# A change to a kernel

A Trainium2 kernel in raw Bass. Each change is traced through the code before it is run; then its result is given, and at the end why.

## The inputs

From the reference program:

~~~python
kernel_name = 'mk_prb_d2_jaxref_r4_3af6a5'
~~~

The reference program's inputs, by name, type and shape:

~~~text
L0_attn_idx: float32 [1, 4096, 256]
L0_attn_n1_w: float32 [256]
L0_attn_n1_b: float32 [256]
L0_attn_Wxg: float32 [256, 1024]
L0_attn_Wdin: float32 [256, 128]
L0_attn_n2_w: float32 [128]
L0_attn_n2_b: float32 [128]
L0_attn_LR: float32 [128]
L0_attn_LI: float32 [128]
L0_attn_CR: float32 [128, 128]
L0_attn_CI: float32 [128, 128]
L0_attn_D: float32 [128]
L0_attn_Wgate: float32 [128, 1024]
L0_attn_Wout: float32 [1024, 256]
L0_attn_bout: float32 [256]
L0_ffn_wqkv: float32 [2, 256, 1536]
L0_ffn_q_scale: float32 [2, 64]
L0_ffn_k_scale: float32 [2, 64]
L0_ffn_wo: float32 [2, 512, 256]
L0_ffn_ln_g: float32 [2, 256]
L0_ffn_ln_b: float32 [2, 256]
L0_ffn_w1: float32 [2, 256, 1364]
L0_ffn_b1: float32 [2, 1364]
L0_ffn_w2: float32 [2, 682, 256]
L0_ffn_b2: float32 [2, 256]
L1_attn_Wk: float32 [256, 256]
L1_attn_Wr: float32 [256, 256]
L1_attn_Wo: float32 [256, 256]
L1_attn_time_decay: float32 [256]
L1_attn_time_first: float32 [256]
L1_ffn_weight: float32 [256, 256]
L1_ffn_disha: float32 [64, 256]
~~~

## The kernel

This version passes the check below. Parts that the changes do not touch are left out, as marked.

~~~python
from contextlib import ExitStack
import numpy as np
import concourse.bass as bass
import concourse.mybir as mybir
F32 = mybir.dt.float32
BF16 = mybir.dt.bfloat16
I32 = mybir.dt.int32
ALU = mybir.AluOpType
ACT = mybir.ActivationFunctionType
AX = mybir.AxisListType.X
P = 128
TOKENS = 4096
DIM = 256
KT = DIM // P
TILES = TOKENS // P
CHUNK = 512
CHUNKS = TOKENS // CHUNK
SUB = CHUNK // P
# ... lines 19 to 21 left out
HEADS = 8
HEAD = 64
PAIRS = HEADS // 2
INNER = HEADS * HEAD
WINDOW = 128
# ... lines 27 to 36 left out
HI, LO = 0, 1
# ... lines 38 to 59 left out
    def __init__(self, sem, per_turn, credit=0):
        self.sem, self.per_turn, self.credit = sem, per_turn, credit
    def at(self, turn, k=None, back=0):
        k = self.per_turn if k is None else k
        return turn * self.per_turn + (self.credit + k - back * self.per_turn)
def product_of_parts(nc, out, w, x, start, stop):
    nc.tensor.matmul(out, w(HI), x(HI), start=start, stop=False)
    nc.tensor.matmul(out, w(LO), x(HI), start=False, stop=False)
    return nc.tensor.matmul(out, w(HI), x(LO), start=False, stop=stop)
def dss_and_windows_and_decay(nc, a, out):
    ctx = ExitStack()
    with ctx:
        def sem(name):
            return ctx.enter_context(nc.semaphore(name))
        def keep(name, shape, dt=F32):
            return ctx.enter_context(nc.sbuf_tensor(name, shape, dt))
        m = {}
        for engine in ("sp", "dve", "act", "pool"):
            m[engine + "_turn"] = sem(engine + "_turn")
        m["ps"] = ctx.enter_context(nc.psum_tensor("banks", [P, 8, 512], F32))
        m["XT"] = keep("XT", [P, KT, TOKENS])
        m["ACC"] = keep("ACC", [P, KT, TOKENS])
        m["ident"] = keep("ident", [P, P])
        m["mirror"] = keep("mirror", [P, P])
        m["layer_parts"] = keep("layer_parts", [P, 2, LAYER_WEIGHTS], BF16)
        m["next_layer"] = nc.dram_tensor("next_layer", [P, 2, LAYER_WEIGHTS], BF16).ap()
        with ExitStack() as stage:
            def sb(name, shape, dt=F32):
                m[name] = stage.enter_context(nc.sbuf_tensor(name, shape, dt))
            sb("U", [P, TILES, P])
            sb("gate_parts", [P, 2, GATE_WEIGHTS], BF16)
            sb("Wdin", [P, KT, P])
            sb("cols", [P, 16])
            sb("n2", [P, 2, P])
            sb("Cr", [P, P])
# ... lines 95 to 106 left out
def stage_tables(nc, a, m, sem):
    C1, C2, C3 = rows_of_turn()
    with ExitStack() as ctx:
        def sb(name, shape, dt=F32):
            return ctx.enter_context(nc.sbuf_tensor(name, shape, dt))
# ... lines 112 to 125 left out
        ps = m["ps"]
# ... lines 127 to 159 left out
        def _(act):
# ... lines 161 to 164 left out
            nc.scalar.activation(mag[:, :], steps[:, :], ACT.Exp, scale=lam[:, 0:1]).then_inc(waves, 1)
# ... lines 166 to 287 left out
        def sb(name, shape, dt=F32):
            return ctx.enter_context(nc.sbuf_tensor(name, shape, dt))
# ... lines 290 to 295 left out
        ps, col, U, XT, ACC = m["ps"], m["cols"], m["U"], m["XT"], m["ACC"]
# ... lines 297 to 426 left out
            def keep(c, s):
                pool.wait_ge(evicted.sem, evicted.at(c, 2))
                g.tensor_copy(ACC[:, :, bass.ds(c * CHUNK, CHUNK)], xl[:, s, :, :]).then_inc(xl_kept.sem, 1)
# ... lines 430 to 442 left out
def stage_lags(nc, a, m, sem):
    with ExitStack() as ctx:
# ... lines 445 to 451 left out
        hankel = ctx.enter_context(nc.sbuf_tensor("hankel", [P, 2, LAG_GROUP, P], F32))
        ps, U, Y1 = m["ps"], m["U"], m["Y1"]
# ... lines 454 to 526 left out
def stage_mix(nc, a, m, sem):
    with ExitStack() as ctx:
        def sb(name, shape, dt=F32):
            return ctx.enter_context(nc.sbuf_tensor(name, shape, dt))
# ... lines 531 to 541 left out
        at = KT * HID
# ... lines 543 to 545 left out
        ps, col, U, Y1, S, E, XT, ACC = (m[k] for k in ("ps", "cols", "U", "Y1", "S", "E", "XT", "ACC"))
# ... lines 547 to 567 left out
        def _(pe):
            mm = nc.tensor.matmul
            def states_in(c):
                if not isinstance(c, int) or c > 0:
                    pe.wait_ge(z_ready.sem, z_ready.at(c, back=1))
                for r in range(2):
                    mm(ps[:, r, :], E[:, r, :], U[:, bass.ds(c * SUB, SUB), :], start=True, stop=True).then_inc(z_in.sem, 1)
            def outputs(c):
# ... lines 576 to 580 left out
                for q in range(SUB):
# ... lines 582 to 584 left out
                    last = mm(o, Y1s[:, q, :], m["mirror"][:, :], start=False, stop=True)
                last.then_inc(y_done.sem, 1)
            def gate(c):
                pe.wait_ge(d_ready.sem, d_ready.at(c))
                pe.wait_ge(x_lo.sem, x_lo.at(c))
                for j in range(HIDT):
# ... lines 591 to 594 left out
                    for kt in range(KT):
                        last = product_of_parts(nc, ps[:, 3 + j % 2, :], lambda r: Wxg[:, r, kt, cols],
                                                lambda r: x_parts[:, r, kt, :], start=(kt == 0), stop=(kt == KT - 1))
                    last.then_inc(xg_done.sem, 1)
                    product_of_parts(nc, ps[:, 5 + j % 2, :], lambda r: Wgate[:, r, cols], lambda r: d_parts[:, r, :],
                                     start=True, stop=True).then_inc(g_done.sem, 1)
                for ot in range(KT):
                    o = ps[:, 7 if ot == 0 else 3, :]
                    for j in range(HIDT):
                        pe.wait_ge(hg_lo.sem, hg_lo.at(c, j + 1))
                        last = product_of_parts(nc, o, lambda r: Wout[:, r, j, ot * P:(ot + 1) * P],
                                                lambda r: hg_parts[:, r, j, :], start=(j == 0), stop=(j == HIDT - 1))
                    last.then_inc(out_done.sem, 1)
# ... lines 608 to 711 left out
        def _(pool):
# ... lines 713 to 732 left out
            def turn(c, more):
                for j in range(HIDT):
                    split_gated(c, j)
                    if more and j == SUB:
                        states(c + 1)
                if more:
                    split_x(c + 1)
            split_x(0)
            states(0)
            with pool.Fori(0, CHUNKS - 1) as c:
                turn(c, True)
            turn(CHUNKS - 1, False)
def stage_windows(nc, a, m, sem):
# ... lines 746 to 751 stand in the diff
        def signal(name, per_turn, credit=0):
            return Signal(sem("wn_" + name), per_turn, credit)
        ps, XT = m["ps"], m["XT"]
        parts = m["layer_parts"]
        to_wo = KT * 3 * INNER
        to_w1 = to_wo + PAIRS * DIM
        to_w2 = to_w1 + KT * 2 * FF
        wqkv = parts[:, :, 0:to_wo].rearrange("p r (k n) -> p r k n", k=KT)
# ... lines 760 to 768 left out
        rotate = sb("rotate", [P, P])
        pairs = sb("pairs", [P, 2, P])
# ... lines 771 to 774 left out
        qz = sb("qz", [P, PAIRS, 2, CHUNK])
        kT = sb("kT", [P, PAIRS, WINDOW + CHUNK])
        V = sb("V", [P, 1 + SUB, INNER])
# ... lines 778 to 780 left out
        squares = norm_work[:, KT:2 * KT, :]
        normed = oT[:, :, 0:KT, :]
        rs = sb("rs", [P, CHUNK])
        wide = sb("wide", [P, 2 * DEEP, CHUNK])
        hh = wide[:, 0:FFT, :].bitcast(BF16).rearrange("p j (r t) -> p r j t", r=2)
        masked = wide[:, 0:DEEP, :].rearrange("p s (e j) -> p s e j", e=2)
        probsT_flat = wide[:, DEEP:2 * DEEP, :]
        probsT = probsT_flat.rearrange("p s (e b j) -> p s e b j", e=2, b=2)
        probs = norm_work[:, :, :].rearrange("p s (e j) -> p s e j", e=2)
        raw = sb("raw", [P, 2, CHUNK])
        ge = raw
        raw2 = sb("raw2", [P, 2, CHUNK])
        hidden = raw2
# ... lines 794 to 796 left out
        top = sb("top", [P, DEEP, 2])
        neg_top = sb("neg_top", [P, DEEP, 2])
# ... lines 799 to 803 left out
        wqkv_in = Signal(sem("wn_wqkv_in"), 16 * 2, credit=16)
        wo_in = Signal(sem("wn_wo_in"), 16, credit=16)
        ffn_in = Signal(sem("wn_ffn_in"), 16 * 2, credit=16)
# ... lines 807 to 814 left out
        shift_ready = signal("shift_ready", 3)
        first_mask = signal("first_mask", 1)
        carried = signal("carried", 2)
        v_done = signal("v_done", SUB)
        v_ready = signal("v_ready", SUB)
        qk_done = signal("qk_done", 2 * PAIRS)
        raw_ready = signal("raw_ready", 2 * PAIRS)
        raw2_ready = signal("raw2_ready", 2 * PAIRS)
        rot_done = signal("rot_done", 2 * PAIRS)
        ss_done = signal("ss_done", 2 * PAIRS)
        rk_ready = signal("rk_ready", 2 * 2 * PAIRS)
        cos_ready = signal("cos_ready", 2 * PAIRS)
        sin_ready = signal("sin_ready", 2 * PAIRS)
        roped = signal("roped", 2 * PAIRS)
        unit_ready = signal("unit_ready", 3 * PAIRS)
        s_done = signal("s_done", UNITS)
        s_masked = signal("s_masked", 3 * UNITS)
# ... lines 832 to 859 left out
        def earlier(eng, signal, turn, k=None, back=1):
            if signal.credit or not isinstance(turn, int) or turn >= back:
                eng.wait_ge(signal.sem, signal.at(turn, k, back))
        def now(eng, signal, turn, k=None):
            eng.wait_ge(signal.sem, signal.at(turn, k))
        def units(j):
            return 2 * j if j <= PAIRS else PAIRS + j
        def probs_turned(eng, turn, u):
            now(eng, pt_odd if u % 2 else pt_even, turn, u // 2 + 1)
        block = ctx.enter_context(nc.Block())
        @block.sync
        def _(sp):
            def load(dst, src, signal_sem):
                sp.dma_start(dst, src).then_inc(signal_sem, 16)
            def load_parts(first, end, signal_sem):
                load(parts[:, :, first:end], m["next_layer"][:, :, first:end], signal_sem)
            def load_rope(turn, chunk):
                for r in range(4):
                    load(rope[32 * r:32 * r + 32, :, :],
                         a["rope"][:, :, bass.ds(chunk * CHUNK, CHUNK)].rearrange("f r t -> r f t"), rope_in.sem)
# ... lines 880 to 883 left out
            load(qk_cols[:, :], a["layer_cols"][0, :, 0:2], wqkv_in.sem)
# ... lines 885 to 891 left out
            load(ff_cols[:, :], a["layer_cols"][0, :, 2:20], ffn_in.sem)
# ... lines 893 to 895 left out
            sp.wait_ge(qk_done.sem, qk_done.at(CHUNKS - 1))
            sp.wait_ge(raw_ready.sem, raw_ready.at(CHUNKS - 1))
            sp.wait_ge(v_done.sem, v_done.at(CHUNKS - 1))
            load_parts(0, to_wo, wqkv_in.sem)
            load(qk_cols[:, :], a["layer_cols"][1, :, 0:2], wqkv_in.sem)
# ... lines 901 to 905 left out
            load_parts(to_w1, LAYER_WEIGHTS, ffn_in.sem)
            load(ff_cols[:, :], a["layer_cols"][1, :, 2:20], ffn_in.sem)
            with sp.Fori(CHUNKS + 1, TURNS) as n:
# ... lines 909 to 911 left out
        def _(pe):
            mm, turn_over = nc.tensor.matmul, nc.tensor.transpose
# ... lines 914 to 967 stand in the diff
                    if u >= 2:
                        probs_turned(pe, n, u - 2)
                    for e in range(2):
                        for b in range(2):
                            at = (2 * e + b) * P
                            last = turn_over(ps[:, 4 + u % 2, at:at + P], probs[:, u % (DEEP + 1), e, b * P:(b + 1) * P],
                                             m["ident"][:, :])
                    last.then_inc(pt_done.sem, 1)
                def weigh_values(u):
# ... lines 977 to 982 left out
                    for e in range(2):
                        h = 2 * p + e
                        for b in range(2):
                            last = mm(ps[e * HEAD:(e + 1) * HEAD, 6 + w % 2, p * P:(p + 1) * P],
                                      V[:, w + b, h * HEAD:(h + 1) * HEAD], probsT[:, u % DEEP, e, b, :],
# ... lines 988 to 999 stand in the diff
                for ot in range(KT):
                    for p in range(PAIRS):
                        last = product_of_parts(nc, ps[:, 7 - ot, :], lambda r: wo[:, r, p, ot * P:(ot + 1) * P],
                                                lambda r: oT[:, r, p, :], start=(p == 0), stop=(p == PAIRS - 1))
# ... lines 1004 to 1009 stand in the diff
                now(pe, squares_ready, n)
                mm(ps[:, 1, :], mean_of[:, :], squares[:, 0, :], start=True, stop=False)
                mm(ps[:, 1, :], mean_of[:, :], squares[:, 1, :], start=False, stop=True).then_inc(var_done.sem, 1)
            def feed_forward(n, layer, next_made):
                now(pe, normed_ready, n)
                pe.wait_ge(ffn_in.sem, layer)
                for j in range(FFT):
                    rows = P if j < FFT - 1 else FF_LAST
# ... lines 1018 to 1026 stand in the diff
                            last = product_of_parts(nc, ps[0:rows, bank, :], lambda r: w1[:, r, kt, at:at + rows],
                                                    lambda r: normed[:, r, kt, :], start=(kt == 0), stop=(kt == KT - 1))
                        last.then_inc(done.sem, 1)
                if next_made is not None:
                    now(pe, rk_ready, next_made)
                for j in range(FFT):
                    rows = P if j < FFT - 1 else FF_LAST
                    now(pe, hh_hi, n, j + 1)
                    for ot in range(KT):
# ... lines 1036 to 1041 stand in the diff
                        now(pe, hh_lo, n, j + 1)
                        last = mm(ps[:, 6 + ot, :], w2[0:rows, HI, j, ot * P:(ot + 1) * P], hh[0:rows, LO, j, :],
# ... lines 1044 to 1061 stand in the diff
            with pe.Fori(CHUNKS, TURNS - 1) as n:
                turn(n, 1, 1)
            turn(TURNS - 1, 1, None)
        @block.vector
        def _(dve):
            v = nc.vector
            def shift(n, chunk, layer):
                if layer == 1:
                    now(dve, x_out, n - CHUNKS)
                if not isinstance(n, int) or n > 0:
                    now(dve, qk_done, n - 1)
                    now(dve, v_done, n - 1)
                v.tensor_scalar(shifted[:, :, 1, 0:1], shifted[:, :, 1, CHUNK:CHUNK + 1], starts[:, 0, bass.ds(n, 1)], None,
                                ALU.mult).then_inc(shift_ready.sem, 1)
                now(dve, shift_ready, n, 1)
                x = XT[:, :, bass.ds(chunk * CHUNK, CHUNK)]
                v.tensor_copy(shifted[:, HI, :, 1:CHUNK + 1], x).then_inc(shift_ready.sem, 1)
                now(dve, shift_ready, n, 2)
                v.tensor_tensor(shifted[:, LO, :, 1:CHUNK + 1], x, shifted[:, HI, :, 1:CHUNK + 1], ALU.subtract)\
                    .then_inc(shift_ready.sem, 1)
            def rope_tile(n, j):
# ... lines 1083 to 1089 left out
                v.tensor_tensor(with_sin[:, j % 2, :], ps[:, 4 + j % 2, :], rope[:, 1 if j < PAIRS else 3, :], ALU.mult)\
                    .then_inc(sin_ready.sem, 1)
            def scale_unit(n, j):
                now(dve, roped, n, j + 1)
                now(dve, rk_ready, n, 2 * j + 2)
                if j < PAIRS:
                    for e in range(2):
                        rows = slice(e * HEAD, (e + 1) * HEAD)
                        v.scalar_tensor_tensor(qz[rows, j, e, :], rk[rows, j % 2, :], QK_SCALE * INV_NORM_MAX,
                                               with_cos[rows, j % 2, :], ALU.min, ALU.mult).then_inc(unit_ready.sem, 1)
# ... lines 1100 to 1106 stand in the diff
                    if j < 2 * PAIRS:
# ... lines 1108 to 1113 stand in the diff
                                ALU.min).then_inc(first_mask.sem, 1)
                now(dve, first_mask, n)
                def mask_and_top(u):
                    w, p = divmod(u, PAIRS)
                    now(dve, s_done, n, u + 1)
                    if u >= DEEP:
                        now(dve, p_ready, n, 2 * (u - DEEP) + 2)
                    v.sem_inc(dve_turn, 1)
                    for e in range(2):
                        v.tensor_tensor_reduce(masked[:, u % DEEP, e, :], ps[:, u % 4, e * 2 * WINDOW:(e + 1) * 2 * WINDOW],
                                               mask_first[:, :] if w == 0 else mask[:, :], 1.0, MASKED,
                                               ALU.add, ALU.max, top[:, u % DEEP, e:e + 1]).then_inc(s_masked.sem, 1)
                    now(dve, s_masked, n, 3 * u + 2)
                    v.tensor_scalar(neg_top[:, u % DEEP, :], top[:, u % DEEP, :], -1.0, None, ALU.mult)\
                        .then_inc(s_masked.sem, 1)
                def norm_probs(u):
                    w, p = divmod(u, PAIRS)
# ... lines 1131 to 1133 left out
                    v.tensor_scalar(probs[:, u % (DEEP + 1), 0, :], probs[:, u % (DEEP + 1), 0, :],
                                    inv_sums[:, w, 2 * p:2 * p + 1], None, ALU.mult).then_inc(p_normed.sem, 1)
                def copy_turned(u):
                    now(dve, pt_done, n, u + 1)
                    if u >= DEEP:
                        now(dve, o_done, n, u - DEEP + 1)
                    v.tensor_copy(probsT_flat[:, u % DEEP, :], ps[:, 4 + u % 2, :]).then_inc(pt_even.sem, 1)
                def split_output(w):
                    now(dve, oT_hi, n, w + 1)
                    v.tensor_tensor(oT[:, LO, :, w * P:(w + 1) * P], ps[:, 6 + w % 2, :].rearrange("p (k t) -> p k t", k=PAIRS),
                                    oT[:, HI, :, w * P:(w + 1) * P], ALU.subtract).then_inc(ot_ready.sem, 1)
                for u in range(UNITS + 7):
                    if u < UNITS:
                        mask_and_top(u)
                    if 1 <= u <= UNITS:
                        norm_probs(u - 1)
                    if 3 <= u < UNITS + 3 and (u - 3) % 2 == 0:
                        copy_turned(u - 3)
                    if u >= 10 and (u - 10) % PAIRS == 0:
                        split_output((u - 10) // PAIRS)
            def middle(n, chunk):
# ... lines 1155 to 1157 left out
                for ot in range(KT):
                    now(dve, wo_done, n, ot + 1)
                    v.tensor_tensor(mid[:, ot, 1:CHUNK + 1], ps[:, 7 - ot, :], XT[:, ot, bass.ds(chunk * CHUNK, CHUNK)],
                                    ALU.add).then_inc(mid_ready.sem, 1)
                now(dve, mean_done, n)
                v.tensor_tensor(centred[:, 0, :], mid[:, 0, 1:CHUNK + 1], ps[:, 0, :], ALU.subtract)\
# ... lines 1164 to 1174 stand in the diff
                                           normed[:, HI, kt, :], ALU.add, ALU.subtract).then_inc(normed_ready.sem, 1)
            def feed_forward(n, chunk):
                for j in range(FFT):
                    rows = P if j < FFT - 1 else FF_LAST
                    now(dve, a_done, n, j + 1)
                    now(dve, ge_ready, n, j + 1)
                    if j >= 2:
                        now(dve, hh_lo, n, j - 1)
                    v.scalar_tensor_tensor(hidden[0:rows, j % 2, :], ps[0:rows, 2 + j % 2, :], ff_cols[0:rows, 4 + j:5 + j],
                                           ge[0:rows, j % 2, :], ALU.add, ALU.mult).then_inc(hidden_ready.sem, 1)
                for ot in range(KT):
                    now(dve, w2_done, n, ot + 1)
                    v.scalar_tensor_tensor(XT[:, ot, bass.ds(chunk * CHUNK, CHUNK)], ps[:, 6 + ot, :],
                                           ff_cols[:, 16 + ot:17 + ot], mid[:, ot, 1:CHUNK + 1],
                                           ALU.add, ALU.add).then_inc(x_out.sem, 1)
            def turn(n, chunk, next_chunk, layer, next_layer):
                if next_chunk is not None:
                    shift(n + 1, next_chunk, next_layer)
# ... lines 1193 to 1201 stand in the diff
            v.memset(mid[:, 1, CHUNK:CHUNK + 1], 0.0).then_inc(edges_zero, 1)
            dve.wait_ge(edges_zero, 2)
# ... lines 1204 to 1210 stand in the diff
            with dve.Fori(CHUNKS, TURNS - 1) as n:
                turn(n, n - CHUNKS, n - CHUNKS + 1, 1, 1)
            turn(TURNS - 1, CHUNKS - 1, None, 1, None)
        @block.scalar
        def _(act):
            f = nc.scalar.activation
            def values(n):
                if not isinstance(n, int) or n > 0:
                    now(act, carried, n)
# ... lines 1220 to 1226 stand in the diff
                    if j >= 2:
                        now(act, rot_done, n, j - 1)
                        now(act, cos_ready, n, j - 1)
                        now(act, ss_done, n, j - 1)
                    scale = qk_cols[:, 0:1] if j < PAIRS else qk_cols[:, 1:2]
                    f(raw[:, j % 2, :], ps[:, 2 + j % 2, :], ACT.Identity, scale=scale).then_inc(raw_ready.sem, 1)
                    f(raw2[:, j % 2, :], ps[:, 2 + j % 2, :], ACT.Square).then_inc(raw2_ready.sem, 1)
                def norms(j):
                    now(act, ss_done, n, j + 1)
                    if j >= 2:
                        now(act, unit_ready, n, units(j - 1))
                    f(rk[:, j % 2, :], ps[:, 6 + j % 2, :], ACT.Ln, scale=2.0**30, bias=consts[:, 1:2])\
                        .then_inc(rk_ready.sem, 1)
                    now(act, rk_ready, n, 2 * j + 1)
                    f(rk[:, j % 2, :], rk[:, j % 2, :], ACT.Exp, scale=-0.5, bias=consts[:, 2:3])\
                        .then_inc(rk_ready.sem, 1)
# ... lines 1243 to 1248 stand in the diff
                def softmax(u):
                    w, p = divmod(u, PAIRS)
                    now(act, s_masked, n, 3 * u + 3)
                    if u > DEEP:
                        now(act, pt_done, n, u - DEEP)
                    for e in range(2):
                        h = 2 * p + e
                        f(probs[:, u % (DEEP + 1), e, :], masked[:, u % DEEP, e, :], ACT.Exp,
                          bias=neg_top[:, u % DEEP, e:e + 1], accum_out=sums[:, w, h:h + 1]).then_inc(p_ready.sem, 1)
                def copy_turned(u):
                    now(act, pt_done, n, u + 1)
                    if u >= DEEP:
                        now(act, o_done, n, u - DEEP + 1)
                    f(probsT_flat[:, u % DEEP, :], ps[:, 4 + u % 2, :], ACT.Copy).then_inc(pt_odd.sem, 1)
                def copy_output(w):
                    now(act, o_done, n, PAIRS * (w + 1))
                    f(oT[:, HI, :, w * P:(w + 1) * P], ps[:, 6 + w % 2, :].rearrange("p (k t) -> p k t", k=PAIRS), ACT.Copy)\
                        .then_inc(oT_hi.sem, 1)
                for u in range(UNITS + 5):
                    if u < UNITS:
                        softmax(u)
                    if 3 <= u < UNITS + 3 and (u - 3) % 2 == 1:
                        copy_turned(u - 3)
                    if u >= 8 and (u - 8) % PAIRS == 0:
                        copy_output((u - 8) // PAIRS)
            def norm_scale(n):
                now(act, var_done, n)
# ... lines 1276 to 1281 stand in the diff
                        .then_inc(normed_hi.sem, 1)
            def gelus(n, next_made):
                if next_made is not None:
                    now(act, rot_done, next_made)
                    now(act, cos_ready, next_made)
# ... lines 1287 to 1300 left out
                        split_hidden(j - 1)
                split_hidden(FFT - 1)
# ... lines 1303 to 1321 stand in the diff
            with act.Fori(CHUNKS, TURNS - 1) as n:
                turn(n, wqkv_in.at(1, 0), 1)
            turn(TURNS - 1, None, 1)
        @block.gpsimd
        def _(pool):
            g = nc.gpsimd
            def carry(n, starts_layer):
                now(pool, o_done, n - 1)
                g.sem_inc(pool_turn, 1)
                if starts_layer:
                    g.memset(kT[:, :, 0:WINDOW], 0.0).then_inc(carried.sem, 1)
                    g.memset(V[:, 0, :], 0.0).then_inc(carried.sem, 1)
                else:
                    g.tensor_copy(kT[:, :, 0:WINDOW], kT[:, :, CHUNK:CHUNK + WINDOW]).then_inc(carried.sem, 1)
                    g.tensor_copy(V[:, 0, :], V[:, SUB, :]).then_inc(carried.sem, 1)
            def queries_and_keys(n):
                now(pool, rope_in, n)
                def cosines(j):
                    now(pool, raw_ready, n, j + 1)
                    if j < 2:
                        earlier(pool, unit_ready, n)
                    else:
                        now(pool, unit_ready, n, units(j - 1))
                    g.tensor_tensor(with_cos[:, j % 2, :], raw[:, j % 2, :], rope[:, 0 if j < PAIRS else 2, :], ALU.mult)\
                        .then_inc(cos_ready.sem, 1)
                    now(pool, cos_ready, n, j + 1)
                for j in range(2 * PAIRS):
                    cosines(j)
                    now(pool, sin_ready, n, j + 1)
                    g.tensor_tensor(with_cos[:, j % 2, :], with_cos[:, j % 2, :], with_sin[:, j % 2, :], ALU.add)\
                        .then_inc(roped.sem, 1)
# ... lines 1353 to 1365 left out
            def turn(n, more, next_starts_layer=False):
                norm_probs(n)
                if more:
                    carry(n + 1, next_starts_layer)
                    queries_and_keys(n + 1)
                split_hidden(n)
            for at, value in ((0, EPS), (1, LN_FLOOR), (2, 15 * float(np.log(2.0)))):
                g.memset(consts[:, at:at + 1], value).then_inc(filled, 1)
            g.memset(qz[:, :, :, :], 0.0).then_inc(qz_zero, 1)
            g.memset(kT[:, :, 0:WINDOW], 0.0).then_inc(carried.sem, 1)
            g.memset(V[:, 0, :], 0.0).then_inc(carried.sem, 1)
# ... lines 1377 to 1383 left out
def stage_decay(nc, a, m, sem, out):
    with ExitStack() as ctx:
        def sb(name, shape, dt=F32):
            return ctx.enter_context(nc.sbuf_tensor(name, shape, dt))
        def signal(name, per_turn, credit=0):
            return Signal(sem("dc_" + name), per_turn, credit)
        def now(eng, signal, turn, k=None):
            eng.wait_ge(signal.sem, signal.at(turn, k))
        def earlier(eng, signal, turn, k=None):
            if signal.credit or not isinstance(turn, int) or turn > 0:
                eng.wait_ge(signal.sem, signal.at(turn, k, 1))
        ps, XT, ACC, ident = m["ps"], m["XT"], m["ACC"], m["ident"]
# ... lines 1396 to 1446 left out
        v_ready = signal("v_ready", KT, credit=KT)
# ... lines 1448 to 1506 left out
        def _(pe):
            mm = nc.tensor.matmul
            def turn_x(n):
                now(pe, x_in, n)
                earlier(pe, rs_ready, n)
                for kt in range(KT):
                    for s in range(SUB):
                        last = nc.tensor.transpose(ps[:, 2 + kt, s * P:(s + 1) * P], x_rows[:, s, kt * P:(kt + 1) * P],
                                                   ident[:, :])
                    last.then_inc(turned.sem, 1)
            def mean(n, slot):
                now(pe, x1_ready, n)
                mm(ps[:, 2, :], mean_of[:, :], x1[:, slot, 0, :], start=True, stop=False)
                mm(ps[:, 2, :], mean_of[:, :], x1[:, slot, 1, :], start=False, stop=True).then_inc(mean_done.sem, 1)
            def variance(n):
                now(pe, squares_ready, n)
                mm(ps[:, 3, :], mean_of[:, :], squares[:, 0, :], start=True, stop=False)
                mm(ps[:, 3, :], mean_of[:, :], squares[:, 1, :], start=False, stop=True).then_inc(var_done.sem, 1)
            def keys_and_receptance(n):
# ... lines 1526 to 1528 left out
                for weights, bank, done in ((WkT, 4, k_done), (WrT, 6, r_done)):
                    for ot in range(KT):
                        for kt in range(KT):
                            last = mm(ps[:, bank + ot, :], weights[:, kt, ot * P:(ot + 1) * P], xn1[:, kt, :],
# ... lines 1533 to 1536 left out
            def residual_and_dense(n, slot):
                earlier(pe, rows_ready, n)
                for s in range(SUB):
# ... lines 1540 to 1543 left out
                    for kt in range(KT):
                        last = mm(rows_of(s)[:, kt * P:(kt + 1) * P], x1[:, slot, kt, tok], ident[:, :], start=False,
                                  stop=False, skip_group_check=True)
                last.then_inc(dense_done.sem, 1)
            def mixed_rows(n):
                now(pe, o_ready, n)
                for s in range(SUB):
                    for kt in range(KT):
                        last = mm(rows_of(s), o[:, kt, s * P:(s + 1) * P], WoT[:, kt, :], start=False,
# ... lines 1553 to 1687 left out
            def norm_scale(n):
                now(act, centred_ready, n)
                f(squares[:, :, :], centred[:, :, :], ACT.Square).then_inc(squares_ready.sem, 1)
                now(act, var_done, n)
                f(rs[:, :], ps[:, 3, :], ACT.Ln, bias=eps[:, 0:1]).then_inc(rs_ready.sem, 1)
                now(act, rs_ready, n, 1)
                f(rs[:, :], rs[:, :], ACT.Exp, scale=-0.5).then_inc(rs_ready.sem, 1)
# ... lines 1695 to 1786 left out
    rotate = np.zeros((P, P), np.float32)
    pairs = np.zeros((P, 2, P), np.float32)
# ... lines 1789 to 1844 left out
~~~

## The check

Each version is built for the chip and then run in the instruction-level simulator with its race detector on. The run must end, and the outputs must be finite and agree with the reference within bounds. A version can fail by a data race, a semaphore race, a deadlock, NaN or inf, wrong values, a read of memory that it has not written, or a refusal by the build. The simulator fills memory that was never written with NaN and refuses most reads of bytes that still belong to an earlier tile. The race detector takes semaphore waits and drains, with what follows from them, as order. Queue order serves between TensorE's matmuls and transposes, except in the row-tile case below; on another engine it does not order a compute instruction's write after an earlier compute instruction's read, whatever the distance. It also counts as data races, when nothing orders them, two engines on one PSUM bank and 32-partition quadrant, reads included; two matmuls from different row tiles of one tiling mode into one bank and quadrant; and two Pool instructions in which different Q7 cores both read or both write the same 16 partitions, the cores being counted from each operand's start partition. A wait on an engine's compute instruction covers its earlier compute instructions. Most reads of SBUF or PSUM bytes last written under another tensor's name are refused, padding included.

## Change 1, to the kernel above

~~~diff
--- before.py
+++ after.py
@@ -746,6 +746,7 @@
     TURNS = LAYERS * CHUNKS
     UNITS = SUB * PAIRS
     DEEP = 3
+    EARLY = 4
     with ExitStack() as ctx:
         def sb(name, shape, dt=F32):
             return ctx.enter_context(nc.sbuf_tensor(name, shape, dt))
@@ -914,54 +915,50 @@
             def shifted_x(kt, w=None):
                 first = (1 if kt == 0 else 0) + (0 if w is None else w * P)
                 return lambda r: shifted[:, r, kt, first:first + (CHUNK if w is None else P)]
-            def values(n, layer):
-                now(pe, shift_ready, n)
-                pe.wait_ge(wqkv_in.sem, layer)
-                for w in range(SUB):
-                    for kt in range(KT):
-                        last = product_of_parts(nc, ps[:, 2 + w, :], shifted_x(kt, w),
-                                                lambda r: wqkv[:, r, kt, 2 * INNER:3 * INNER],
-                                                start=(kt == 0), stop=(kt == KT - 1))
-                    last.then_inc(v_done.sem, 1)
-            def queries_and_keys(n):
-                def project(j):
-                    if j < 2:
-                        now(pe, v_ready, n, j + 1)
-                    else:
-                        now(pe, raw_ready, n, j - 1)
-                        now(pe, raw2_ready, n, j - 1)
-                    for kt in range(KT):
-                        last = product_of_parts(nc, ps[:, 2 + j % 2, :], lambda r: wqkv[:, r, kt, j * P:(j + 1) * P],
-                                                shifted_x(kt), start=(kt == 0), stop=(kt == KT - 1))
-                    last.then_inc(qk_done.sem, 1)
-                def rotate_and_sum(j):
-                    now(pe, raw_ready, n, j + 1)
-                    if j < 2:
-                        now(pe, v_ready, n, j + 3)
-                    else:
-                        now(pe, sin_ready, n, j - 1)
-                    mm(ps[:, 4 + j % 2, :], rotate[:, :], raw[:, j % 2, :], start=True, stop=True).then_inc(rot_done.sem, 1)
-                    now(pe, raw2_ready, n, j + 1)
-                    if j >= 2:
-                        now(pe, rk_ready, n, 2 * (j - 2) + 1)
-                    mm(ps[:, 6 + j % 2, :], pairs[:, 0 if j < PAIRS else 1, :], raw2[:, j % 2, :], start=True, stop=True).then_inc(ss_done.sem, 1)
-                for j in range(2 * PAIRS + 1):
-                    if j < 2 * PAIRS:
-                        project(j)
-                    if j >= 1:
-                        rotate_and_sum(j - 1)
-            def attend(n):
-                def scores(u):
-                    w, p = divmod(u, PAIRS)
-                    if u == 0:
-                        now(pe, unit_ready, n)
-                        now(pe, carried, n)
-                    if u >= 4:
-                        now(pe, s_masked, n, 3 * (u - 4) + 2)
-                    for e in range(2):
-                        last = mm(ps[:, u % 4, e * 2 * WINDOW:(e + 1) * 2 * WINDOW], qz[:, p, e, w * P:(w + 1) * P],
-                                  kT[:, p, w * P:w * P + 2 * WINDOW], start=True, stop=True)
-                    last.then_inc(s_done.sem, 1)
+            def values(n, w):
+                if w == 0:
+                    now(pe, shift_ready, n)
+                for kt in range(KT):
+                    last = product_of_parts(nc, ps[:, 2 + w, :], shifted_x(kt, w),
+                                            lambda r: wqkv[:, r, kt, 2 * INNER:3 * INNER],
+                                            start=(kt == 0), stop=(kt == KT - 1))
+                last.then_inc(v_done.sem, 1)
+            def project(n, j):
+                if j < 2:
+                    now(pe, v_ready, n, j + 1)
+                else:
+                    now(pe, raw_ready, n, j - 1)
+                    now(pe, raw2_ready, n, j - 1)
+                for kt in range(KT):
+                    last = product_of_parts(nc, ps[:, 2 + j % 2, :], lambda r: wqkv[:, r, kt, j * P:(j + 1) * P],
+                                            shifted_x(kt), start=(kt == 0), stop=(kt == KT - 1))
+                last.then_inc(qk_done.sem, 1)
+            def rotate_and_sum(n, j):
+                now(pe, raw_ready, n, j + 1)
+                if j < 2:
+                    now(pe, v_ready, n, j + 3)
+                else:
+                    now(pe, sin_ready, n, j - 1)
+                mm(ps[:, 4 + j % 2, :], rotate[:, :], raw[:, j % 2, :], start=True, stop=True).then_inc(rot_done.sem, 1)
+                now(pe, raw2_ready, n, j + 1)
+                if j >= 2:
+                    now(pe, rk_ready, n, 2 * (j - 2) + 1)
+                mm(ps[:, 6 + j % 2, :], pairs[:, 0 if j < PAIRS else 1, :], raw2[:, j % 2, :], start=True, stop=True)\
+                    .then_inc(ss_done.sem, 1)
+            def scores(n, u):
+                w, p = divmod(u, PAIRS)
+                if u >= EARLY:
+                    now(pe, s_masked, n, 3 * (u - EARLY) + 2)
+                for e in range(2):
+                    last = mm(ps[:, u % EARLY, e * 2 * WINDOW:(e + 1) * 2 * WINDOW], qz[:, p, e, w * P:(w + 1) * P],
+                              kT[:, p, w * P:w * P + 2 * WINDOW], start=True, stop=True)
+                last.then_inc(s_done.sem, 1)
+            def first_scores(n):
+                now(pe, unit_ready, n)
+                now(pe, carried, n)
+                for u in range(EARLY):
+                    scores(n, u)
+            def attend(n, next_made):
                 def turn_probs(u):
                     now(pe, p_normed, n, u + 1)
                     now(pe, p_normed_too, n, u + 1)
@@ -988,12 +985,15 @@
                                       start=(b == 0), stop=(b == 1))
                     last.then_inc(o_done.sem, 1)
                 for u in range(UNITS + 5):
-                    if u < UNITS:
-                        scores(u)
+                    if EARLY <= u < UNITS:
+                        scores(n, u)
                     if 3 <= u < UNITS + 3:
                         turn_probs(u - 3)
                     if u >= 5:
                         weigh_values(u - 5)
+                    if next_made is not None and u in (UNITS + 1, UNITS + 3):
+                        now(pe, s_masked, n)
+                        values(next_made, (u - UNITS) // 2)
             def project_out(n, layer):
                 now(pe, ot_ready, n)
                 pe.wait_ge(wo_in.sem, layer)
@@ -1004,6 +1004,7 @@
                     last.then_inc(wo_done.sem, 1)
             def mean(n):
                 now(pe, mid_ready, n)
+                now(pe, s_masked, n)
                 mm(ps[:, 0, :], mean_of[:, :], mid[:, 0, 1:CHUNK + 1], start=True, stop=False)
                 mm(ps[:, 0, :], mean_of[:, :], mid[:, 1, 0:CHUNK], start=False, stop=True).then_inc(mean_done.sem, 1)
             def variance(n):
@@ -1018,9 +1019,12 @@
                     if j >= 2:
                         now(pe, hidden_ready, n, j - 1)
                     elif next_made is not None:
-                        now(pe, raw2_ready, next_made)
-                        now(pe, raw_ready, next_made)
-                        now(pe, sin_ready, next_made)
+                        tile = 2 * PAIRS - 2 + j
+                        if j == 1:
+                            rotate_and_sum(next_made, tile)
+                        now(pe, raw2_ready, next_made, tile + 1)
+                        now(pe, raw_ready, next_made, tile + 1)
+                        now(pe, sin_ready, next_made, tile + 1)
                     for bank, first, done in ((2 + j % 2, 0, a_done), (4 + j % 2, FF, g_done)):
                         for kt in range(KT):
                             at = first + j * P
@@ -1036,6 +1040,8 @@
                         for r in (HI, LO):
                             mm(ps[:, 6 + ot, :], w2[0:rows, r, j, ot * P:(ot + 1) * P], hh[0:rows, HI, j, :],
                                start=(j == 0 and r == HI), stop=False)
+                if next_made is not None:
+                    first_scores(next_made)
                 for ot in range(KT):
                     for j in range(FFT):
                         rows = P if j < FFT - 1 else FF_LAST
@@ -1044,18 +1050,38 @@
                                   start=False, stop=(j == FFT - 1))
                     last.then_inc(w2_done.sem, 1)
             def turn(n, layer, next_layer):
-                attend(n)
+                more = next_layer is not None
+                if more:
+                    pe.wait_ge(wqkv_in.sem, wqkv_in.at(next_layer, 0))
+                attend(n, n + 1 if more else None)
+                if more:
+                    probs_turned(pe, n, UNITS - 2)
+                    values(n + 1, 2)
                 project_out(n, wo_in.at(layer, 0))
+                if more:
+                    probs_turned(pe, n, UNITS - 1)
+                    values(n + 1, 3)
                 mean(n)
-                if next_layer is not None:
-                    values(n + 1, wqkv_in.at(next_layer, 0))
+                if more:
+                    project(n + 1, 0)
+                    project(n + 1, 1)
                 variance(n)
-                if next_layer is not None:
-                    queries_and_keys(n + 1)
-                feed_forward(n, ffn_in.at(layer, 0), None if next_layer is None else n + 1)
+                if more:
+                    rotate_and_sum(n + 1, 0)
+                    for j in range(2, 2 * PAIRS):
+                        project(n + 1, j)
+                        rotate_and_sum(n + 1, j - 1)
+                feed_forward(n, ffn_in.at(layer, 0), n + 1 if more else None)
             pe.wait_ge(consts_in, 16 * N_CONSTS)
-            values(0, wqkv_in.at(0, 0))
-            queries_and_keys(0)
+            pe.wait_ge(wqkv_in.sem, wqkv_in.at(0, 0))
+            for w in range(SUB):
+                values(0, w)
+            for j in range(2 * PAIRS):
+                project(0, j)
+                if j >= 1:
+                    rotate_and_sum(0, j - 1)
+            rotate_and_sum(0, 2 * PAIRS - 1)
+            first_scores(0)
             with pe.Fori(0, CHUNKS - 1) as n:
                 turn(n, 0, 0)
             turn(CHUNKS - 1, 0, 1)
@@ -1100,7 +1126,7 @@
                 else:
                     v.scalar_tensor_tensor(kT[:, j - PAIRS, recent], rk[:, j % 2, :], INV_NORM_MAX,
                                            with_cos[:, j % 2, :], ALU.min, ALU.mult).then_inc(unit_ready.sem, 1)
-            def queries_and_keys(n):
+            def queries_and_keys(n, last_turn):
                 if not isinstance(n, int) or n > 0:
                     now(dve, carried, n)
                 for j in range(2 * PAIRS + 1):
@@ -1108,6 +1134,10 @@
                         rope_tile(n, j)
                     if j >= 1:
                         scale_unit(n, j - 1)
+                    if last_turn is not None and j == 2:
+                        scale_centred(last_turn)
+                    if last_turn is not None and j == 2 * PAIRS - 1:
+                        split_normed(last_turn)
             def attend(n):
                 now(dve, unit_ready, n)
                 v.tensor_scalar(mask_first[:, 0:WINDOW], mask[:, 0:WINDOW], starts[:, 1, bass.ds(n, 1)], None,
@@ -1164,11 +1194,12 @@
                     .then_inc(centred_ready.sem, 1)
                 v.tensor_tensor(centred[:, 1, :], mid[:, 1, 0:CHUNK], ps[:, 0, :], ALU.subtract)\
                     .then_inc(centred_ready.sem, 1)
-            def scale_normed(n):
+            def scale_centred(n):
                 now(dve, rs_ready, n)
                 for kt in range(KT):
                     v.scalar_tensor_tensor(squares[:, kt, :], centred[:, kt, :], ff_cols[:, kt:kt + 1], rs[:, :],
                                            ALU.mult, ALU.mult).then_inc(scaled.sem, 1)
+            def split_normed(n):
                 for kt in range(KT):
                     now(dve, normed_hi, n, kt + 1)
                     v.scalar_tensor_tensor(normed[:, LO, kt, :], squares[:, kt, :], ff_cols[:, 2 + kt:3 + kt],
@@ -1193,9 +1224,11 @@
                 attend(n)
                 middle(n, chunk)
                 dve.wait_ge(ffn_in.sem, ffn_in.at(layer, 0))
-                scale_normed(n)
                 if next_chunk is not None:
-                    queries_and_keys(n + 1)
+                    queries_and_keys(n + 1, n)
+                else:
+                    scale_centred(n)
+                    split_normed(n)
                 feed_forward(n, chunk)
             v.sem_inc(x_out.sem, x_out.credit)
             v.memset(shifted[:, :, 1, CHUNK:CHUNK + 1], 0.0).then_inc(edges_zero, 1)
@@ -1204,7 +1237,7 @@
             dve.wait_ge(qz_zero, 1)
             dve.wait_ge(consts_in, 16 * N_CONSTS)
             shift(0, 0, 0)
-            queries_and_keys(0)
+            queries_and_keys(0, None)
             with dve.Fori(0, CHUNKS - 1) as n:
                 turn(n, n, n + 1, 0, 0)
             turn(CHUNKS - 1, CHUNKS - 1, 0, 0, 1)
@@ -1220,7 +1253,7 @@
                 for w in range(SUB):
                     now(act, v_done, n, w + 1)
                     f(V[:, 1 + w, :], ps[:, 2 + w, :], ACT.Copy).then_inc(v_ready.sem, 1)
-            def queries_and_keys(n, loads):
+            def queries_and_keys(n, loads, last_turn):
                 act.wait_ge(wqkv_in.sem, loads)
                 def copies(j):
                     now(act, qk_done, n, j + 1)
@@ -1243,6 +1276,10 @@
                 for j in range(2 * PAIRS + 1):
                     if j < 2 * PAIRS:
                         copies(j)
+                    if last_turn is not None and j == 1:
+                        norm_scale(last_turn)
+                    if last_turn is not None and j == PAIRS:
+                        split_normed(last_turn)
                     if j >= 1:
                         norms(j - 1)
             def attend(n):
@@ -1276,6 +1313,7 @@
                 f(rs[:, :], ps[:, 1, :], ACT.Ln, bias=consts[:, 0:1]).then_inc(rs_ready.sem, 1)
                 now(act, rs_ready, n, 1)
                 f(rs[:, :], rs[:, :], ACT.Exp, scale=-0.5).then_inc(rs_ready.sem, 1)
+            def split_normed(n):
                 for kt in range(KT):
                     now(act, scaled, n, kt + 1)
                     f(normed[:, HI, kt, :], squares[:, kt, :], ACT.Identity, bias=ff_cols[:, 2 + kt:3 + kt])\
@@ -1303,19 +1341,21 @@
                 nc.scalar.preload_act_table_set(EXP_AND_LN)
             def turn(n, loads, layer):
                 attend(n)
+                if loads is not None:
+                    values(n + 1)
                 now(act, centred_ready, n)
                 f(squares[:, :, :], centred[:, :, :], ACT.Square).then_inc(squares_ready.sem, 1)
+                act.wait_ge(ffn_in.sem, ffn_in.at(layer, 0))
                 if loads is not None:
-                    values(n + 1)
-                act.wait_ge(ffn_in.sem, ffn_in.at(layer, 0))
-                norm_scale(n)
-                if loads is not None:
-                    queries_and_keys(n + 1, loads)
+                    queries_and_keys(n + 1, loads, n)
+                else:
+                    norm_scale(n)
+                    split_normed(n)
                 gelus(n, None if loads is None else n + 1)
             act.wait_ge(filled, 3)
             nc.scalar.preload_act_table_set(EXP_AND_LN)
             values(0)
-            queries_and_keys(0, wqkv_in.at(0, 0))
+            queries_and_keys(0, wqkv_in.at(0, 0), None)
             with act.Fori(0, CHUNKS - 1) as n:
                 turn(n, wqkv_in.at(0, 0), 0)
             turn(CHUNKS - 1, wqkv_in.at(1, 0), 0)
~~~

### Trace

1. Hunks in order.
   - Constants: `EARLY = 4`.
   - PE: `values(n, w)` is split per window (banks 2 to 5). `project` (banks 2, 3), `rotate_and_sum` (banks 4, 5 and 6, 7) and `scores` (banks 0 to 3) become separate functions, and `first_scores` is new.
   - PE `attend`: u < 4 scores are dropped, and `values(next_made, 0 and 1)` enter at u = 17 and 19.
   - PE `mean`: an extra `s_masked` wait.
   - PE `feed_forward`: the waits become per tile, `rotate_and_sum(next_made, 7)` sits at j == 1, and `first_scores` comes before the LO products.
   - PE `turn` and prologue are reordered.
   - DVE: `scale_normed` is split into `scale_centred` (j == 2) and `split_normed` (j == 7), both inside `queries_and_keys`.
   - ACT: `norm_scale` moves to j == 1, `split_normed` to j == 4, and `values(n+1)` directly after `attend`.

2. Early values. At u = 17, `(17-16)//2` = 0 gives bank 2, and u = 19 gives 1, bank 3. Does a mask read of the scores still hold these banks? `now(pe, s_masked, n)` asks for all 48 increments, so DVE has finished with banks 0 to 3. Could that wait stall? `mask_and_top(15)` needs `s_done` 16, issued at u = 15, and `p_ready` for unit 12. `softmax(12)` waits `pt_done` 9 - 1 = 8, issued by u = 10. It completes.

3. Values 2 and 3. Bank 4 was last read by the even copies: `probs_turned(pe, n, 14)` asks `pt_even` 14//2+1 = 8, all of them. Bank 5: `probs_turned(pe, n, 15)` asks `pt_odd` 8, all of them. Both banks are free before the new matmuls.

4. The V tile. ACT now runs `values(n + 1)` right after `attend(n)`. Could V be overwritten while `weigh_values` reads it? ACT waits `carried` for n+1, and Pool's `carry(n+1)` waits `now(pool, o_done, n - 1)` with its own n being n+1, hence all of turn n. Ordered. Its fourth `v_done` comes after `project_out(n)`, which needs `ot_ready`. That needs `oT_hi` from ACT's already passed `attend`, so no cycle.

5. Weights. `pe.wait_ge(wqkv_in.sem, ...)` now stands before `attend`. At n = 7 the target is 32+16 = 48. SP's printed waits are `qk_done`, `raw_ready` and `v_done` for turn 7, all produced during turn 6. The wait is satisfiable as far as the printed lines show.

6. `first_scores(n+1)` writes banks 0 to 3 during the feed-forward. Bank 0 was read for `centred`, before `squares_ready`. Bank 1 was read by Ln, before `rs_ready`, `scaled` and `normed_ready`. Banks 2 and 3 are read for `hidden`, and PE has by then waited `hh_hi` for every j, which follows `hidden_ready`. For `qz` and `kT` it waits `unit_ready` and `carried`. No unordered access is left there.

7. PE order after `mean(n)` for n = 0: `project(1,0)`, `project(1,1)`, `variance(0)`, `rotate_and_sum(1,0)`, then j = 2 to 7 with `project(1,j)` and `rotate_and_sum(1,j-1)`. The last rotation issued in this loop is tile 6, so `rot_done` for turn 1 stands at 7 of 8. Then comes `feed_forward(0, ..., 1)`.

8. First placements in the tile loops. DVE at j = 0 needs rotation 0, which follows `variance`. ACT at j = 1 does `copies(1)` (`qk_done` 2, issued before `variance`), then `norm_scale`, needing `var_done`, which PE issues after `squares_ready`. ACT computed the squares before entering the loop. DVE at j = 2 does `rope_tile(2)`, `scale_unit(1)` (needs `rk_ready` 4, from ACT j = 2), then `scale_centred`, needing `rs_ready` from ACT j = 1. ACT at j = 4 waits `scaled`, given by DVE j = 2. All of these proceed.

9. Does the other placement, DVE `split_normed` at `j == 2 * PAIRS - 1` = 7, also proceed? In that trip the body runs `if j < 2 * PAIRS:` with `rope_tile(n, j)` first, then `scale_unit(n, 6)`, and only then `split_normed(last_turn)`. `rope_tile(1, 7)` multiplies `ps[:, 4 + j % 2, :]`, bank 5, the product of rotation tile 7, into `with_sin` and increments `sin_ready` to 8. Its opening lines are left out. The tile's data exist only once `rot_done` reaches 8, so a wait for it belongs there.

10. Where is rotation 7 issued? In PE `feed_forward`, under `if j == 1: rotate_and_sum(next_made, tile)` with tile = 8 - 2 + 1 = 7. The first line of that function is `now(pe, normed_ready, n)`, ahead of the whole j loop. In the printed lines, `normed_ready` is incremented by DVE's `split_normed`, the instruction that writes `normed[:, LO, kt, :]`.

11. Following the chain for n = 0: PE waits for `normed_ready` of turn 0. DVE would give it in trip 7, behind `rope_tile(1, 7)` on its in-order queue. `rope_tile(1, 7)` waits for `rot_done` 8 of turn 1. PE gives that only after passing the `normed_ready` wait. No other engine issues either event. The cycle needs no particular timing.

12. Could anything loosen it? ACT's `split_normed` at j = 4 supplies only `normed_hi`. The prologue rotates tile 7 of turn 0 only. A credit on `normed_ready` cannot be seen, but the LO half is read by the feed-forward products, so the wait must cover the current turn. If `rope_tile` lacked the `rot_done` wait, bank 5 would be raced between DVE and PE instead. The PE wait `sin_ready` 7 at j = 0 fits a DVE that has finished tile 6 only. The split would have had to sit before trip 7 for that scheme.

13. Remaining places in `feed_forward`. Tile 6 guards banks 2 and 4 at j = 0, and tile 7 guards banks 3 and 5 at j = 1. `gelus` waits the full `rot_done` before writing `ge`, which is `raw`. With rotation 7 at j == 1 and no hidden wait below j = 2, that part is consistent.

14. Forecast: the early values and early scores are ordered by step 2, 3, 4 and 6. The PE and DVE cycle of steps 9 to 11 arises in the first turn on every schedule, before any output is made. A race on bank 5 would need an omitted wait and ranks below it. A stop in deadlock is expected.

Verdict before the run: it deadlocks (chance of passing: 4 in 100).

### Result

The version deadlocked.

~~~text
DeadlockException: Deadlock detected!
simulate(): machine quiescent with 6 timeline(s) still parked — deadlock:
  Core 0: DVE waits for PE, PE waits for DVE.
  The program has branches, so an instruction said to be still to come may never run.
  Core 0: DVE is stuck at I-5559 (EventSemaphore, just before kernel.py:1116): wn_rot_done (Sem172) is 15 and must be >= 16. PE I-3046 (Matmult, kernel.py:942) adds 1 on each pass of its loop, and PE is stuck in that loop at I-3161; 23 more instructions would add to it.
  Core 0: PE is stuck at I-3161 (EventSemaphore, just before kernel.py:66): wn_normed_ready (Sem200) is 0 and must be >= 2. DVE I-5567 (TensorScalarPtr, kernel.py:1205) would add 1, but comes 4 instructions after I-5559, where DVE is stuck; 7 more instructions would add to it.
  Core 0: PL is stuck at I-8179 (TensorTensor, kernel.py:1391): wn_sin_ready (Sem176) is 15 and must be >= 16. DVE I-5486 (TensorTensor, kernel.py:1116) adds 1 on each pass of its loop, and DVE is stuck in that loop at I-5559; 23 more instructions would add to it.
  Core 0: SP is stuck at I-2424 (EventSemaphore, just before kernel.py:874): wn_roped (Sem177) is 15 and must be >= 16. PL I-8111 (TensorTensor, kernel.py:1391) adds 1 on each pass of its loop, and PL is stuck in that loop at I-8179; 23 more instructions would add to it.
  Core 0: ACT is stuck at I-7150 (RegisterAlu, just before kernel.py:1271): wn_ss_done (Sem173) is 15 and must be >= 16. PE I-3048 (Matmult, kernel.py:946) adds 1 on each pass of its loop, and PE is stuck in that loop at I-3161; 23 more instructions would add to it.
~~~

## Trying a fix

Steps 9 to 12 found it: DVE at `wn_rot_done` 15 of 16 is `rope_tile(1, 7)`, likely its left-out wait; PE at `wn_normed_ready` 0 of 2 stands before rotation 7. Pool, SP and ACT only follow. `split_normed` must leave trip 7 for trip 6.

~~~diff
--- before.py
+++ after.py
@@ -1137,5 +1137,5 @@
                     if last_turn is not None and j == 2:
                         scale_centred(last_turn)
-                    if last_turn is not None and j == 2 * PAIRS - 1:
+                    if last_turn is not None and j == 2 * PAIRS - 2:
                         split_normed(last_turn)
             def attend(n):
~~~

Trip 6 needs rotation 6 and `norms(5)`, both available before `normed_ready`; ACT's `normed_hi` comes at j == 4. PE then finds `sin_ready` 7 for its first feed-forward tile and issues rotation 7, which frees trip 7 on DVE. No buffer or count changes. The feed-forward and the early scores have not yet run in this order, so a race hidden behind the deadlock, or one in left-out lines, is the main risk. Chance of passing: 85 in 100.

The patched version passed the check.

The run confirms that the split in trip 6 lets the version finish, and that no race or wrong value was hidden behind the deadlock in the feed-forward and early scores; the patched version was not run on a chip. The patch cures the fault and keeps the split inside the tile loop, one trip earlier. No second place needs mending. Trip 6 is not the only place that would do, as "must" suggests: by the code, the split put ahead of `rope_tile` in trip 7 would break the cycle too, since it gives DVE the same order. The wait in `rope_tile` stands in left-out lines, but the message puts a `wn_rot_done` wait just before the instruction that adds to `wn_sin_ready`, so "likely" can go.

## Why change 1 failed

The rule is in the code: on in-order queues, two engines deadlock when each stops at a wait that only a later instruction of the other can meet. Before the change, DVE ran all of `scale_normed(n)` ahead of `queries_and_keys(n + 1)`, and PE issued every rotation ahead of `feed_forward`. The Trainium skill's page on debugging hangs lists unsatisfiable semaphore waits as a cause, so a chip would hang too (not run).

The trace in hindsight. The forecast was right, by the real cause. Steps 9 to 11 decided it.

Step 2 is false in "`softmax(12)` waits `pt_done` 9 - 1 = 8, issued by u = 10": `u - DEEP` is 12 - 3 = 9, and the ninth increment comes from `turn_probs(8)` at u = 11. Its conclusion, that no stall arises there, stands.

Step 9 inferred the `rot_done` wait from left-out lines of `rope_tile`; the message bears it out. Step 12 left a credit on `normed_ready` open; the message's value and target in turn 0 rule it out. Its race on bank 5 supposes that wait absent; for tile 7 the result would then be a stale read and not a race, because PE issues rotation 7 only after `normed_ready`, which DVE would give after that read. Step 6 also leans on the left-out `split_hidden`; the patched version's pass shows no race there.

To carry over. When work of one turn is interleaved into a tile loop of the next, check for each trip that what precedes the moved block on its queue does not wait, directly or through other engines, for something issued only after that block's own signal; here the last tile, held back into `feed_forward`, was the one to check.
